# A change to a kernel

A Trainium2 kernel in raw Bass for eight cores. Each change is traced through the code before it is run; then its result is given, and at the end why.

## The inputs

From the reference program:

~~~python
kernel_name = 'mk_prb_d1_jaxref_1024_d8624e'
def setup_inputs(seed: int = 0):
    np.random.seed(seed)
    _w = jnp.asarray
    def _L0_attn_setup():
        import jax, jax.numpy as jnp
        import numpy as np
        B, S, D, H = (2, 2048, 1024, 16)
        HD = D // H
        key = jax.random.key(seed)
        ks = jax.random.split(key, 5)
        return {'x': jax.random.normal(ks[0], (B, S, D), dtype=jnp.float32), 'qkv_w': jax.random.normal(ks[1], (3 * D, D), dtype=jnp.float32) * (1.0 / np.sqrt(D)), 'qkv_b': jax.random.normal(ks[2], (3 * D,), dtype=jnp.float32) * 0.02, 'proj_w': jax.random.normal(ks[3], (D, D), dtype=jnp.float32) * (1.0 / np.sqrt(D)), 'proj_b': jax.random.normal(ks[4], (D,), dtype=jnp.float32) * 0.02}
    _L0_attn_in = _L0_attn_setup()
    def _L0_ffn_setup():
        import jax, jax.numpy as jnp
        import numpy as np
        B, T, D = (2, 2048, 1024)
        E, K, FF = (8, 2, 4096)
        def _reference_tuple_inner(x, gate_w, gate_b, w1, b1, w2, b2):
            n_experts = w1.shape[0]
            gate_logits = x @ gate_w + gate_b
            topk_vals, topk_idx = jax.lax.top_k(gate_logits, K)
            topk_w = jax.nn.softmax(topk_vals, axis=-1)
            onehot = jax.nn.one_hot(topk_idx, n_experts, dtype=x.dtype)
            comb = jnp.sum(onehot * topk_w[..., None], axis=2)
            h = jax.nn.gelu(jnp.einsum('btd,edf->ebtf', x, w1) + b1[:, None, None, :], approximate=False)
            y = jnp.einsum('ebtf,efd->ebtd', h, w2) + b2[:, None, None, :]
            output = jnp.einsum('ebtd,bte->btd', y, comb)
            expert_counts = jnp.sum(onehot, axis=(0, 1, 2)).astype(jnp.float32)
            return (output, gate_logits, topk_idx, expert_counts)
        key = jax.random.key(seed)
        ks = jax.random.split(key, 4)
        scale = 0.02
        return {'x': jax.random.normal(ks[0], (B, T, D), jnp.float32), 'gate_w': jax.random.normal(ks[1], (D, E), jnp.float32) * scale, 'gate_b': jnp.zeros((E,), jnp.float32), 'w1': jax.random.normal(ks[2], (E, D, FF), jnp.float32) * scale, 'b1': jnp.zeros((E, FF), jnp.float32), 'w2': jax.random.normal(ks[3], (E, FF, D), jnp.float32) * scale, 'b2': jnp.zeros((E, D), jnp.float32)}
    _L0_ffn_in = _L0_ffn_setup()
    _d = {
        "L0_attn_x": _L0_attn_in["x"],
        "L0_attn_qkv_w": _L0_attn_in["qkv_w"],
        "L0_attn_qkv_b": _L0_attn_in["qkv_b"],
        "L0_attn_proj_w": _L0_attn_in["proj_w"],
        "L0_attn_proj_b": _L0_attn_in["proj_b"],
        "L0_ffn_gate_w": _L0_ffn_in["gate_w"],
        "L0_ffn_gate_b": _L0_ffn_in["gate_b"],
        "L0_ffn_w1": _L0_ffn_in["w1"],
        "L0_ffn_b1": _L0_ffn_in["b1"],
        "L0_ffn_w2": _L0_ffn_in["w2"],
        "L0_ffn_b2": _L0_ffn_in["b2"],
    }
    _x0 = _d["L0_attn_x"]
    _d["L0_attn_x"] = jax.random.normal(jax.random.fold_in(jax.random.key(seed), 1), (8, 2048, 1024), dtype=_x0.dtype)
    del _x0
    return _d
~~~

## The kernel

This version passes the check below. Parts that the changes do not touch are left out, as marked.

~~~python
import numpy as np
import concourse.bass as bass
import concourse.mybir as mybir
from concourse.bass_utils import run_bass_kernel_spmd
F32 = mybir.dt.float32
BF16 = mybir.dt.bfloat16
U8 = mybir.dt.uint8
AF = mybir.ActivationFunctionType
ALU = mybir.AluOpType
AX = mybir.AxisListType
S = 2048
DM = 1024
H = 16
E = 8
FF = 4096
NT = 16
ND = 8
NFT = 32
QC = 512
NQC = S // QC
BT = 256
NB = 2 * S // BT + E - 1
NCK = 16
NALT = 4
LAG = 3
NU = 1024
NS1 = 512
LEAD = 28
NXR = 4
NPR = 8
AVLAG = (6, 6, 6, 5, 5, 5, 5, 4, 4, 4, 4, 3, 3, 3, 3, 3)
def build_program():
    nc = bass.Bass("TRN2", target_bir_lowering=False)
    d_x = nc.dram_tensor("x", [S, DM], F32, kind="ExternalInput").ap()
    d_wqk = nc.dram_tensor("wqk", [8, 128, 2048], F32, kind="ExternalInput").ap()
    d_wv = nc.dram_tensor("wv", [2, 128, 4096], F32, kind="ExternalInput").ap()
    d_proj = nc.dram_tensor("proj", [128, 8192], F32, kind="ExternalInput").ap()
    d_gw = nc.dram_tensor("gw", [128, 64], F32, kind="ExternalInput").ap()
    d_we = [[nc.dram_tensor(f"w{k + 1}_{c}", [E * 128, 2048], F32, kind="ExternalInput").ap()
             for k in range(2)] for c in range(NCK)]
    d_b2 = nc.dram_tensor("b2", [8, 1024], F32, kind="ExternalInput").ap()
    d_qkvb = nc.dram_tensor("qkvb", [128, 16], F32, kind="ExternalInput").ap()
    d_projb = nc.dram_tensor("projb", [1, 1024], F32, kind="ExternalInput").ap()
    d_gateb = nc.dram_tensor("gateb", [128, 8], F32, kind="ExternalInput").ap()
    d_b1r = nc.dram_tensor("b1r", [E * 128, NFT], F32, kind="ExternalInput").ap()
    d_bv = nc.dram_tensor("bv", [128, 8], F32, kind="ExternalInput").ap()
    d_cbf = nc.dram_tensor("cbf", [128, 384], BF16, kind="ExternalInput").ap()
    d_cf = nc.dram_tensor("cf", [128, 112], F32, kind="ExternalInput").ap()
    d_y = nc.dram_tensor("y", [S, DM], F32, kind="ExternalOutput").ap()
    d_xd = nc.dram_tensor("xd", [NB * BT, DM], BF16).ap()
    d_ys = nc.dram_tensor("ys", [NB * BT, DM], BF16).ap()
    d_x1 = nc.dram_tensor("x1", [S, DM], F32).ap()
    sb = nc.alloc_sbuf_tensor
    cbf = sb("cbf_sb", [128, 384], BF16)
    ident, upper, ones128 = cbf[:, 0:128], cbf[:, 128:256], cbf[:, 256:384]
    cf = sb("cf_sb", [128, 112], F32)
    c_prio, c_low, c_step = cf[:, 0:8], cf[:, 8:72], cf[:, 72:80]
    c_blk, c_row = cf[:, 80:80 + NB], cf[:, 104:105]
    qkvb = sb("qkvb_sb", [128, 16], F32)
    gatebbc = sb("gatebbc_sb", [128, 8], F32)
    b2x = sb("b2x", [10, 1024], BF16)
    gwbf = sb("gwbf", [128, 64], BF16)
    bvbf = sb("bvbf", [128, 8], BF16)
    combT = sb("combT", [10, S], BF16)
    cols = sb("cols", [128, 28], F32)
    rz4 = [cols[:, 4 * i:4 * i + 4] for i in range(2)]
    epscol = cols[:, 16:17]
    mqparts = [sb(f"mqparts{i}", [128, 32], F32) for i in range(2)]
    mqbf = [sb(f"mqbf{i}", [128, 8], BF16) for i in range(2)]
    mqT = [sb(f"mqT{i}", [8, 128], BF16) for i in range(2)]
    combbf = sb("combbf", [128, NT, E], BF16)
    G3 = [128, NT, E]
    wts = sb("wts", [128, 2 * NT], F32)
    wt1, wt2 = wts[:, 0:NT], wts[:, NT:2 * NT]
    p1 = sb("p1", [128, NT], mybir.dt.uint32)
    p2 = sb("p2", [128, NT], mybir.dt.uint32)
    widx = sb("widx", [128, NB], mybir.dt.uint32)
    nidx = sb("nidx", [128, NB], mybir.dt.uint32)
    nidx2 = sb("nidx2", [128, NB], mybir.dt.uint32)
    b1k = [sb(f"b1k{i}", [128, NFT], F32) for i in range(2)]
    K = 1024
    arena = nc.alloc_sbuf_tensor("arena", [128, 198 * K], U8)
    abase = nc.lookup_mloc(arena).addr
    def at(name, shape, dtype, off):
        return nc.alloc_sbuf_tensor_at(name, shape, dtype, offset=abase + off)
    xnT = at("xnT", [128, ND * S], BF16, 0)
    v_sb = at("v_sb", [128, 16 * 16 * 65], BF16, 32 * K)
    q0, q1, k0, k1 = ([at(f"{n}_{i}", [128, S], BF16, (65 + 16 * i + 4 * j) * K) for i in range(3)]
                      for j, n in enumerate(("q0", "q1", "k0", "k1")))
    wqkbf = [at(f"wqkbf{i}", [128, 2048], BF16, 113 * K + i * 4 * K) for i in range(2)]
    prob = [at(f"prob{i}", [128, QC], BF16, 121 * K + i * K) for i in range(NPR)]
    aot = [at(f"aot{i}", [128, S], BF16, 129 * K + i * 4 * K) for i in range(2)]
    aoutT = at("aoutT", [128, ND * S], BF16, 140 * K)
    stg = [at(f"stg{i}", [128, 1024], F32, 172 * K + i * 4 * K) for i in range(4)]
    xring = [at(f"xring{i}", [128, 1024], F32, (81, 85, 89, 129)[i] * K) for i in range(NXR)]
    xsq = at("xsq", [128, 1024], F32, 93 * K)
    wvbf = at("wvbf", [128, 8192], BF16, 97 * K)
    b2f32 = at("b2f32", [8, 1024], F32, 121 * K)
    zero = at("zero", [128, 1024], BF16, 137 * K + 512)
    gwf = at("gwf", [128, 64], F32, 127 * K)
    bvf = at("bvf", [128, 8], F32, 127 * K + 256)
    xntok = at("xntok", [128, NT * DM], BF16, 140 * K)
    RT = 192 * K
    gl, oh1, oh2, rt, pos, car, rin = (at(n, G3, F32, RT + i * 512) for i, n in
                                       enumerate(("gl", "oh1", "oh2", "rt", "pos", "car", "rin")))
    hot = at("hot", G3, BF16, RT + 3584)
    gm = at("gm", [128, 6 * NT], F32, RT + 3840)
    gm1, gm2, gmx, gex, fp1, fp2 = (gm[:, i * NT:(i + 1) * NT] for i in range(6))
    rsm = at("rsm", [128, 128], F32, RT + 4224)
    n_e, nb_e, st_e, end_e = (rsm[:, 8 * i:8 * i + 8] for i in range(4))
    be = rsm[:, 32:32 + NB]
    fwidx = rsm[:, 80:80 + NB]
    r64 = at("r64", [128, 64], F32, RT + 4736)
    rbe = at("rbe", [128, NB * 8], F32, RT + 4992)
    projb = at("projb", [1, 1024], F32, 188 * K)
    rowc = at("rowc", [1, 1024], F32, 172 * K)
    rowhl = at("rowhl", [1, 2048], BF16, 176 * K)
    projbf = at("projbf", [128, 8192], BF16, 65 * K)
    xin = [at(f"xin{i}", [128, 1024], F32, 97 * K + i * 4 * K) for i in range(2)]
    x1o = [at(f"x1o{i}", [128, 1024], F32, 105 * K + i * 4 * K) for i in range(2)]
    CKO = [0, 8, 16, 24, 113, 81, 89, 121, 32, 40, 48, 56, 129, 65, 73, 97]
    wck = [at(f"wck{c}", [128, 4096], BF16, CKO[c] * K) for c in range(NCK)]
    wodd = [at(f"wodd{c}", [128, 4096], BF16, (105, 140, 148, 156)[c] * K) for c in range(NALT)]
    def chunk(b, c):
        return wodd[c] if c < NALT and b % 2 == 1 else wck[c]
    xl = [at(f"xl{i}", [128, 1024], BF16, 180 * K + i * 2 * K) for i in range(4)]
    hb = [at(f"hb{i}", [128, BT], BF16, 188 * K + i * 512) for i in range(4)]
    yo = [at(f"yo{i}", [128, 1024], BF16, 164 * K + i * 2 * K) for i in range(4)]
    xT = [at(f"xT{i}", [128, ND * BT], BF16, 172 * K + i * 4 * K) for i in range(2)]
    xf = [at(f"xf{i}", [128, 1024], F32, 32 * K + i * 4 * K) for i in range(3)]
    yf = [at(f"yf{i}", [128, 2048], BF16, 44 * K + i * 4 * K) for i in range(3)]
    ff1 = [at(f"ff1{i}", [128, 1024], F32, 0 + i * 4 * K) for i in range(2)]
    fout = [at(f"fout{i}", [128, 1024], F32, 8 * K + i * 4 * K) for i in range(2)]
    pg = [nc.alloc_psum_tensor(f"pg{i}", [128, 1024], F32) for i in range(4)]
    pgb = [pg[i][:, :].bitcast(BF16) for i in range(4)]
    def half(i, hh):
        return pg[i][:, hh * 512: (hh + 1) * 512]
    names = (
        "pre pre_cast memset cast ns nm sq va iv r xn ln_tr ln_ev v_mm v_ev g_mm route expd "
        "rk_mm comb ct_tr ct_ev qk_mm qk_ev s1_mm red mqb mq_tr mq_ev s2_mm exp av_mm rz av_ev "
        "at_tr at_ev rc_mm rowc rowd pj_mm pj_ev zero disp xt_tr xt_ev f1_mm gelu f2_mm "
        "ev_act ev_dve fsum fadd"
    ).split()
    sm = {n: nc.alloc_semaphore("s_" + n) for n in names}
    def sems(name, n):
        return [nc.alloc_semaphore(f"s_{name}{i}") for i in range(n)]
    s_x, s_stg, s_mq, s_xin, s_x1 = sems("x", NXR), sems("stg", 4), sems("mq", 4), sems("xin", 2), sems("x1", 2)
    s_w, s_wodd, s_b1, s_xl, s_ys = sems("w", NCK), sems("wodd", NALT), sems("b1", 2), sems("xl", 4), sems("ys", 4)
    s_xf, s_yf, s_out = sems("xf", 3), sems("yf", 3), sems("out", 2)
    xnT_r = xnT[:, :].rearrange("p (d t) -> p d t", d=ND)
    xntok_r = xntok[:, :].rearrange("p (t c) -> p t c", t=NT)
    v_ap = v_sb[:, :].rearrange("p (k h c) -> p k h c", k=16, c=65)
    aot_r = [a[:, :].rearrange("p (t c) -> p t c", t=NT) for a in aot]
    xT_r = [a[:, :].rearrange("p (d t) -> p d t", d=ND) for a in xT]
    LNC = [(8, 9, 10, 11, 13, 14), (20, 21, 22, 23, 24, 25)]
    def per_tile(a):
        return a.unsqueeze(2).to_broadcast(G3)
    def per_expert(a):
        return a.unsqueeze(1).to_broadcast(G3)
    N_QK = 8
    N_PJ = N_QK + 16
    N_END = N_PJ + 8
    M = half(3, 1)
    Mb = pgb[3][:, 1024:2048]
    vbank = [half(2, 0), half(2, 1), half(0, 1), half(1, 1)]
    def v_groups(tt):
        def upto(t):
            return min(3 * (t - 4), 2 * t) if 5 <= t < NT else 0 if t < 5 else 2 * NT
        return range(upto(tt - 1), upto(tt))
    def av_units(u):
        return [a for a in range(max(0, u - 6), min(NU, u - 2)) if a + AVLAG[a % 16] == u]
    def s1_step(u):
        n = u // 2 + LEAD
        return n if u % 2 == 0 and u < NU and n < NS1 else None
    def mq_chunk(u):
        return (u + 20) // 32 if u % 32 == 12 and (u + 20) // 32 < 32 else None
    R_HOT, R_GAP, R_RANK, R_COPY, R_END = 13, 14, 20, 22, 68
    def sync_program(e):
# ... lines 179 to 182 left out
        def load(src):
            nonlocal n
            if n >= 4:
                e.wait_ge(sm["cast"], n - 3)
            e.dma_start(stg[n % 4][:, :], src).then_inc(s_stg[n % 4], 16)
            n += 1
        def load_wv(k):
            load(d_wv[k // 4][:, (k % 4) * 1024:(k % 4 + 1) * 1024])
        def load_wqk(q):
            for k in range(2):
                load(d_wqk[q][:, k * 1024:(k + 1) * 1024])
        def load_proj(k):
            load(d_proj[:, k * 1024:(k + 1) * 1024])
        for tt in range(NT):
# ... lines 197 to 226 left out
        for i in range(4, 8):
            load_proj(i)
        e.wait_ge(sm["rowc"], 4)
        for i in range(2):
            e.dma_start(b2x[8 + i:9 + i, :], rowhl[0:1, i * 1024:(i + 1) * 1024]
                        ).then_inc(sm["rowd"], 16)
        for tt in range(NT):
            if tt >= 2:
                e.wait_ge(sm["pj_ev"], tt - 1)
            e.dma_start(xin[tt % 2][:, :], d_x[tt * 128:(tt + 1) * 128, :]).then_inc(s_xin[tt % 2], 16)
            if tt >= 1:
                e.wait_ge(sm["pj_ev"], tt)
                e.dma_start(d_x1[(tt - 1) * 128:tt * 128, :], x1o[(tt - 1) % 2][:, :]
                            ).then_inc(s_x1[(tt - 1) % 2], 16)
        e.wait_ge(sm["pj_ev"], NT)
        e.dma_start(d_x1[(NT - 1) * 128:NT * 128, :], x1o[(NT - 1) % 2][:, :]
                    ).then_inc(s_x1[(NT - 1) % 2], 16)
        def load_block(b):
            for tk in range(2):
                j = 2 * b + tk
                if j >= 4:
                    e.wait_ge(sm["xt_tr"], j - 3)
                e.dma_start(xl[j % 4][:, :], d_xd[j * 128:(j + 1) * 128, :]).then_inc(s_xl[j % 4], 16)
        e.wait_ge(sm["disp"], 16 * 2 * NT)
        load_block(0)
        for b in range(NB):
            if b + 1 < NB:
                load_block(b + 1)
            for tk, ev in enumerate(("ev_dve", "ev_act")):
                j = 2 * b + tk
                e.wait_ge(sm[ev], b + 1)
                e.dma_start(d_ys[j * 128:(j + 1) * 128, :], yo[j % 4][:, :]).then_inc(s_ys[j % 4], 16)
        for i in range(2):
            e.wait_ge(s_x1[i], 16 * (NT // 2))
        for tt in range(NT):
# ... lines 262 to 273 left out
    def tensor_program(e):
        e.wait_ge(sm["pre"], 128)
        def v_group(v):
            tt, nh = divmod(v, 2)
            e.wait_ge(sm["cast"], 4 * (nh + 1))
            e.wait_ge(sm["ln_ev"], tt + 1)
            if v >= 4:
                e.wait_ge(sm["v_ev"], v - 3)
            for dt in range(ND):
                ins = e.matmul(vbank[v % 4], xnT_r[:, dt, tt * 128:(tt + 1) * 128],
                               wvbf[:, nh * 4096 + dt * 512:nh * 4096 + (dt + 1) * 512],
                               start=(dt == 0), stop=(dt == ND - 1))
            ins.then_inc(sm["v_mm"])
        def gate(tt):
            e.wait_ge(sm["ln_ev"], tt + 1)
            for dt in range(ND):
                ins = e.matmul(half(3, 0)[:, tt * 8:tt * 8 + 8], xnT_r[:, dt, tt * 128:(tt + 1) * 128],
                               gwbf[:, dt * 8:(dt + 1) * 8],
                               start=(dt == 0), stop=(dt == ND - 1))
            ins.then_inc(sm["g_mm"])
        e.wait_ge(sm["pre_cast"], 3)
        for tt in range(NT):
# ... lines 296 to 298 left out
            for dt in range(ND):
                ins = e.transpose(pgb[tt % 2][:, dt * 128:(dt + 1) * 128],
                                  xntok_r[:, tt, dt * 128:(dt + 1) * 128], ident)
            ins.then_inc(sm["ln_tr"])
            if tt >= 1:
                gate(tt - 1)
# ... lines 305 to 309 left out
        def qk(q, g, dt, bank):
            which, n4 = divmod(g, 4)
            if g == 0 and dt == 0:
                e.wait_ge(sm["cast"], N_QK + 2 * q + 2)
            ins = e.matmul(bank, wqkbf[q % 2][:, dt * 256 + which * 128:dt * 256 + which * 128 + 128],
                           xnT_r[:, dt, n4 * 512:(n4 + 1) * 512], start=(dt == 0), stop=(dt == ND - 1))
            if dt == ND - 1:
                ins.then_inc(sm["qk_mm"])
        def s1(n):
            q, qt, kn = n // 64, n % 64 // 4, n % 4
            if n % 64 == 0:
                e.wait_ge(sm["qk_ev"], 16 * (q + 1))
            if n >= 2:
                e.wait_ge(sm["red"], n - 1)
            e.matmul(half(n % 2, 0), q0[q % 3][0:64, qt * 128:(qt + 1) * 128],
                     k0[q % 3][0:64, kn * 512:(kn + 1) * 512], start=True, stop=True)
            e.matmul(half(n % 2, 1), q1[q % 3][64:128, qt * 128:(qt + 1) * 128],
                     k1[q % 3][64:128, kn * 512:(kn + 1) * 512], start=True, stop=True
                     ).then_inc(sm["s1_mm"])
        def mq(k):
            e.wait_ge(sm["mqb"], k + 1)
            e.transpose(Mb[0:8, 0:128], mqbf[k % 2][:, :], ident).then_inc(sm["mq_tr"])
        def s2(u):
            q, qc, h, kt = u // 128, u % 128 // 32, u % 32 // 16, u % 16
            if u % 128 == 0:
                e.wait_ge(sm["memset"], 8 + 4 * min(q, 2))
            if u % 32 == 0:
                e.wait_ge(s_mq[qc], 128 * (q + 1))
            if u >= 2:
                e.wait_ge(sm["exp"], u - 1)
            kk, qq, rows = (k0, q0, 65) if h == 0 else (k1, q1, 128)
            e.matmul(half(2, u % 2), kk[q % 3][0:rows, kt * 128:(kt + 1) * 128],
                     qq[q % 3][0:rows, qc * QC:(qc + 1) * QC], start=True, stop=True
                     ).then_inc(sm["s2_mm"])
        def av(u):
            q, h, kt, g = u // 128, u % 32 // 16, u % 16, u // 16
            if kt == 0 and g >= 1:
                e.wait_ge(sm["av_ev"], g)
            e.wait_ge(sm["exp"], u + 1)
            vo = (kt * 16 + 2 * q + h) * 65
            for qt in range(4):
                ins = e.matmul(half(3, 0)[:, qt * 65:qt * 65 + 65], prob[u % NPR][:, qt * 128:(qt + 1) * 128],
                               v_sb[:, vo:vo + 65], start=(kt == 0 and qt == 0), stop=(kt == 15),
                               skip_group_check=True)
            ins.then_inc(sm["av_mm"])
        def at_turn(q, blk):
            e.wait_ge(sm["av_ev"], 8 * q + 4 * blk + 4)
            for j in range(8):
                ins = e.transpose(Mb[:, j * 128:(j + 1) * 128], aot_r[q % 2][:, blk * 8 + j, :], ident)
            ins.then_inc(sm["at_tr"])
        e.wait_ge(sm["v_ev"], 2 * NT)
        for g in range(8):
# ... lines 362 to 365 left out
            if g == 5:
                e.wait_ge(sm["route"], R_HOT)
                hot_f = hot[:, :, :].rearrange("p t e -> p (t e)")
                e.matmul(half(3, 0)[:, 0:128], upper, hot_f, start=True, stop=True).then_inc(sm["rk_mm"])
                e.matmul(half(3, 1)[:, 0:128], ones128, hot_f, start=True, stop=True).then_inc(sm["rk_mm"])
        for n in range(LEAD):
            s1(n)
# ... lines 373 to 381 left out
        for u in range(NU):
# ... lines 383 to 388 left out
            if q < 8 and u % 16 < 8:
                if u % 16 == 0:
                    if u % 32 == 16 and mq_chunk(u - 4) is not None:
                        e.wait_ge(sm["mq_ev"], mq_chunk(u - 4) + 1)
                    elif u % 128 in (32, 64) and u >= 128:
                        e.wait_ge(sm["at_ev"], 2 * (u // 128 - 1) + u % 128 // 32)
                    elif u == 0:
                        e.wait_ge(sm["mq_ev"], 1)
                qk(q, u % 128 // 16, u % 16, M)
            if u % 16 == 12:
                if q < 8:
                    e.wait_ge(sm["qk_ev"], 16 * q + 2 * (u % 128 // 16 + 1))
                elif u % 32 == 12:
                    e.wait_ge(sm["at_ev"], (u // 128 - 1) * 2 + (0 if u % 128 < 32 else 1 if u % 128 < 64 else 2))
                elif u % 128 in (28, 60, 124) and mq_chunk(u - 16) is not None:
                    e.wait_ge(sm["mq_ev"], mq_chunk(u - 16) + 1)
# ... lines 405 to 408 left out
                if u == 7 * 128 + 92:
                    e.wait_ge(sm["red"], NS1)
                    for blk in range(2):
                        for j in range(8):
                            ins = e.transpose(pgb[1][0:8, blk * 1024 + j * 128:blk * 1024 + (j + 1) * 128],
                                              combbf[:, blk * 8 + j, :], ident)
                        ins.then_inc(sm["ct_tr"])
                if u == 7 * 128 + 124:
                    at_turn(7, 0)
        e.wait_ge(sm["cast"], N_END)
        for hh in range(2):
            for dti in range(ND):
                ins = e.matmul(half(0, hh)[0:1, :], bvbf[:, dti:dti + 1],
                               projbf[:, dti * 1024 + hh * 512:dti * 1024 + hh * 512 + 512],
                               start=(dti == 0), stop=(dti == ND - 1))
        ins.then_inc(sm["rc_mm"])
        for u in range(NU, NU + 6):
            for a in av_units(u):
                av(a)
        e.wait_ge(sm["at_ev"], 15)
        at_turn(7, 1)
        e.wait_ge(sm["ct_ev"], 2)
        e.wait_ge(sm["exp"], NU)
        e.wait_ge(sm["at_ev"], 16)
        for tt in range(NT):
            if tt >= 2:
                e.wait_ge(sm["pj_ev"], tt - 1)
            for hh in range(2):
                po = half(1 + tt % 2, hh)
                for dti in range(ND):
                    e.matmul(po, aoutT[:, dti * 2048 + tt * 128:dti * 2048 + (tt + 1) * 128],
                             projbf[:, dti * 1024 + hh * 512:dti * 1024 + hh * 512 + 512],
                             start=(dti == 0), stop=False)
                if tt == 0 and hh == 0:
                    e.wait_ge(sm["rowd"], 32)
                ins = e.matmul(po, combT[:, tt * 128:(tt + 1) * 128], b2x[:, hh * 512:(hh + 1) * 512],
                               start=False, stop=True)
            ins.then_inc(sm["pj_mm"])
        def transpose_block(b):
            for tk in range(2):
                j = 2 * b + tk
                e.wait_ge(s_xl[j % 4], 16 * (j // 4 + 1))
                if j >= 2:
                    e.wait_ge(sm["xt_ev"], j - 1)
                for dt in range(ND):
                    ins = e.transpose(pgb[1][:, tk * 1024 + dt * 128:tk * 1024 + (dt + 1) * 128],
                                      xl[j % 4][:, dt * 128:(dt + 1) * 128], ident)
                ins.then_inc(sm["xt_tr"])
        e.wait_ge(sm["rowc"], 4)
        e.wait_ge(sm["pj_ev"], NT)
        e.wait_ge(sm["av_ev"], 64)
        transpose_block(0)
        for s in range(NB * NFT + LAG):
            if s < NB * NFT:
                b, ft = divmod(s, NFT)
                if ft == 0:
                    e.wait_ge(sm["xt_ev"], 2 * b + 2)
                if ft % 2 == 0:
                    c = ft // 2
                    if c < NALT and b % 2 == 1:
                        e.wait_ge(s_wodd[c], 32 * (b // 2 + 1))
                    elif c < NALT:
                        e.wait_ge(s_w[c], 32 * (b // 2 + 1))
                    else:
                        e.wait_ge(s_w[c], 32 * (b + 1))
                if s >= 2:
                    e.wait_ge(sm["gelu"], s - 1)
                for dt in range(ND):
                    ins = e.matmul(half(0, s % 2)[:, 0:BT],
                                   chunk(b, ft // 2)[:, (ft % 2) * 1024 + dt * 128:(ft % 2) * 1024 + (dt + 1) * 128],
                                   xT_r[b % 2][:, dt, :], start=(dt == 0), stop=(dt == ND - 1))
                ins.then_inc(sm["f1_mm"])
                if ft == 16 and b + 1 < NB:
                    transpose_block(b + 1)
            if s >= LAG:
                b, ft = divmod(s - LAG, NFT)
                e.wait_ge(sm["gelu"], s - LAG + 1)
                if ft == 0 and b >= 1:
                    e.wait_ge(sm["ev_dve"], b)
                    e.wait_ge(sm["ev_act"], b)
                w2 = 2048 + (ft % 2) * 1024
                for tk in range(2):
                    for hh in range(2):
                        ins = e.matmul(half(2 + tk, hh), hb[(s - LAG) % 4][:, tk * 128:(tk + 1) * 128],
                                       chunk(b, ft // 2)[:, w2 + hh * 512:w2 + hh * 512 + 512],
                                       start=(ft == 0), stop=(ft == NFT - 1))
                if ft % 2 == 1:
                    ins.then_inc(sm["f2_mm"])
    def scalar_program(e):
        e.wait_ge(sm["memset"], 4)
        e.wait_ge(sm["pre"], 128)
        def v_evict(v):
            tt, nh = divmod(v, 2)
            e.wait_ge(sm["v_mm"], v + 1)
            e.activation(v_ap[:, tt, nh * 8:(nh + 1) * 8, 0:64],
                         vbank[v % 4].rearrange("p (h c) -> p h c", h=8),
                         AF.Identity, bias=0.0, scale=1.0).then_inc(sm["v_ev"])
        for tt in range(NT + 2):
            if tt < NT:
                cNS, cNM, cS2, cR, cVA, cIV = (cols[:, j:j + 1] for j in LNC[tt % 2])
                e.wait_ge(sm["ns"], tt + 1)
                e.activation(cNM, cNS, AF.Identity, bias=0.0, scale=1.0 / DM).then_inc(sm["nm"])
                e.wait_ge(sm["nm"], tt + 1)
                e.activation(xsq[:, :], xring[tt % NXR][:, :], AF.Square, bias=cNM, scale=1.0,
                             accum_out=cS2).then_inc(sm["sq"])
                e.wait_ge(sm["sq"], tt + 1)
                e.activation(cVA, cS2, AF.Identity, bias=epscol, scale=1.0 / DM).then_inc(sm["va"])
            if 1 <= tt <= NT:
                cNS, cNM, cS2, cR, cVA, cIV = (cols[:, j:j + 1] for j in LNC[(tt - 1) % 2])
                e.wait_ge(sm["iv"], tt)
                e.activation(cR, cIV, AF.Sqrt, bias=0.0, scale=1.0).then_inc(sm["r"])
            for v in v_groups(tt - 2):
                v_evict(v)
            if tt >= 2:
                e.wait_ge(sm["ln_tr"], tt - 1)
                e.activation(xnT_r[:, :, (tt - 2) * 128:(tt - 1) * 128],
                             pgb[tt % 2][:, 0:1024].rearrange("p (d c) -> p d c", d=ND),
                             AF.Identity, bias=0.0, scale=1.0).then_inc(sm["ln_ev"])
        e.dma_start(d_xd.rearrange("(b p) c -> p b c", p=128),
                    zero[:, :].unsqueeze(1).to_broadcast([128, NB * BT // 128, DM])).then_inc(sm["zero"], 16)
        for v in v_groups(NT):
            v_evict(v)
        def qk_evict(q, g, bank):
            which, n4 = divmod(g, 4)
            e.wait_ge(sm["qk_mm"], 8 * q + g + 1)
            for h, dst in enumerate(((q0, q1), (k0, k1))[which]):
                e.activation(dst[q % 3][64 * h:64 * h + 64, n4 * 512:(n4 + 1) * 512],
                             bank[64 * h:64 * h + 64, :], AF.Identity,
                             bias=qkvb[64 * h:64 * h + 64, which * 8 + q:which * 8 + q + 1], scale=1.0
                             ).then_inc(sm["qk_ev"])
        def mq_evict(k):
            e.wait_ge(sm["mq_tr"], k + 1)
            if k >= 2:
                e.wait_ge(s_mq[(k - 2) % 4], 128 * ((k - 2) // 4 + 1))
            e.activation(mqT[k % 2][:, :], Mb[0:8, 0:128], AF.Identity, bias=0.0, scale=1.0
                         ).then_inc(sm["mq_ev"])
        def at_evict(q, blk):
            e.wait_ge(sm["at_tr"], 2 * q + blk + 1)
            if q == 0 and blk == 0:
                e.wait_ge(sm["disp"], 16 * 2 * NT)
            e.activation(aoutT[:, q * 2048 + blk * 1024:q * 2048 + (blk + 1) * 1024], Mb,
                         AF.Identity, bias=0.0, scale=1.0).then_inc(sm["at_ev"])
        for g in range(8):
            qk_evict(0, g, half(2, g % 2))
            if g == 1:
                e.wait_ge(sm["route"], R_GAP)
                e.activation(gex, gmx, AF.Exp, bias=0.0, scale=1.0).then_inc(sm["expd"])
        for g in range(8):
            if g == 5:
                mq_evict(0)
            qk_evict(1, g, half(2, g % 2))
        for u in range(NU):
            e.wait_ge(sm["s2_mm"], u + 1)
            if u >= NPR:
                e.wait_ge(sm["av_mm"], u - NPR + 1)
            e.activation(prob[u % NPR][:, :], half(2, u % 2), AF.Exp, bias=0.0, scale=1.0 / 8.0
                         ).then_inc(sm["exp"])
            q = u // 128 + 2
            if q < 8 and u % 16 == 8:
                qk_evict(q, u % 128 // 16, M)
            if u % 16 == 13:
                if mq_chunk(u - 1) is not None:
                    mq_evict(mq_chunk(u - 1))
                if u % 128 in (29, 61) and u >= 128:
                    at_evict(u // 128 - 1, u % 128 // 32)
                if u == 7 * 128 + 93:
                    for blk in range(2):
                        e.wait_ge(sm["ct_tr"], blk + 1)
                        e.activation(combT[0:8, blk * 1024:(blk + 1) * 1024],
                                     pgb[1][0:8, blk * 1024:(blk + 1) * 1024],
                                     AF.Identity, bias=0.0, scale=1.0).then_inc(sm["ct_ev"])
                if u == 7 * 128 + 125:
                    at_evict(7, 0)
        at_evict(7, 1)
        for s in range(NB * NFT + LAG):
            if s < NB * NFT:
                b, ft = divmod(s, NFT)
                if ft == 0:
                    e.wait_ge(s_b1[b % 2], 16 * (b // 2 + 1))
                e.wait_ge(sm["f1_mm"], s + 1)
                e.activation(hb[s % 4][:, :], half(0, s % 2)[:, 0:BT], AF.Gelu,
                             bias=b1k[b % 2][:, ft:ft + 1], scale=1.0).then_inc(sm["gelu"])
            if s >= LAG and (s - LAG) % NFT == NFT - 1:
                b = (s - LAG) // NFT
                j = 2 * b + 1
                e.wait_ge(sm["f2_mm"], 16 * (b + 1))
                if b >= 2:
                    e.wait_ge(s_ys[j % 4], 16 * (j // 4))
                e.activation(yo[j % 4][:, :], pg[3][:, :], AF.Identity, bias=0.0, scale=1.0
                             ).then_inc(sm["ev_act"])
    def route_tokens(e):
        n = 0
        def done(ins):
            nonlocal n
            n += 1
            ins.then_inc(sm["route"])
        def ready():
            if n >= 1:
                e.wait_ge(sm["route"], n)
        e.wait_ge(sm["g_mm"], NT)
        ready()
        done(e.tensor_tensor(gl[:, :, :], half(3, 0)[:, 0:128].rearrange("p (t e) -> p t e", e=E),
                             per_expert(gatebbc[:, :]), ALU.add))
        yield
# ... lines 613 to 669 left out
        for tt in range(1, NT):
# ... lines 671 to 741 left out
        for oh, fp, pp in ((oh1, fp1, p1), (oh2, fp2, p2)):
# ... lines 743 to 751 left out
    def vector_program(e):
# ... lines 753 to 757 left out
        def cast(dst):
            nonlocal n
            e.wait_ge(s_stg[n % 4], 16 * (n // 4 + 1))
            e.tensor_copy(dst, stg[n % 4][:, :]).then_inc(sm["cast"])
            n += 1
        def cast_wqk(q, k):
            if q >= 2 and k == 0:
                e.wait_ge(sm["qk_mm"], 8 * (q - 1))
            cast(wqkbf[q % 2][:, k * 1024:(k + 1) * 1024])
        for tt in range(NT + 1):
# ... lines 768 to 801 left out
        def normalize(g):
# ... lines 803 to 809 left out
            if q >= 2:
                e.wait_ge(sm["at_tr"], 2 * (q - 1))
            e.tensor_tensor(aot_r[q % 2][:, qc * 4:qc * 4 + 4, h * 64:h * 64 + 64], acc[:, :, 0:64],
                            rz4[g % 2].unsqueeze(2).to_broadcast([128, 4, 64]), ALU.mult
# ... lines 814 to 821 left out
        for u in range(NU + 6):
            if s1_step(u) is not None:
                reduce(s1_step(u))
            if u < R_END - R_COPY:
                next(route)
            if u >= 18 and u % 16 == 2:
                normalize((u - 18) // 16)
            q = u // 128 + 3
            if q < 8 and u % 128 in (60, 62):
                cast_wqk(q, (u % 128 - 60) // 2)
            if u >= 7 * 128 + 76 and (u - 76) % 6 == 2 and n < N_END:
                k = n - N_PJ
                if k == 0:
                    e.wait_ge(sm["s2_mm"], 7 * 128)
                cast(projbf[:, k * 1024:(k + 1) * 1024])
        assert n == N_END and sum(1 for _ in route) == 0, n
        e.wait_ge(sm["rc_mm"], 1)
        e.tensor_tensor(rowc[:, :], pg[0][0:1, :], projb[:, :], ALU.add).then_inc(sm["rowc"])
        e.wait_ge(sm["rowc"], 1)
        e.tensor_copy(rowhl[:, 0:1024], rowc[:, :]).then_inc(sm["rowc"])
        e.wait_ge(sm["rowc"], 2)
        e.tensor_tensor(rowc[:, :], rowc[:, :], rowhl[:, 0:1024], ALU.subtract).then_inc(sm["rowc"])
        e.wait_ge(sm["rowc"], 3)
        e.tensor_copy(rowhl[:, 1024:2048], rowc[:, :]).then_inc(sm["rowc"])
        for tt in range(NT):
            e.wait_ge(sm["pj_mm"], tt + 1)
            e.wait_ge(s_xin[tt % 2], 16 * (tt // 2 + 1))
            if tt >= 2:
                e.wait_ge(s_x1[tt % 2], 16 * (tt // 2))
            e.tensor_tensor(x1o[tt % 2][:, :], pg[1 + tt % 2][:, :], xin[tt % 2][:, :], ALU.add
                            ).then_inc(sm["pj_ev"])
        def spread_block(b):
            for tk in range(2):
                e.wait_ge(sm["xt_tr"], 2 * b + tk + 1)
                e.tensor_copy(xT_r[b % 2][:, :, tk * 128:(tk + 1) * 128],
                              pgb[1][:, tk * 1024:(tk + 1) * 1024].rearrange("p (d c) -> p d c", d=ND)
                              ).then_inc(sm["xt_ev"])
        spread_block(0)
        for b in range(NB):
            if b + 1 < NB:
                spread_block(b + 1)
            j = 2 * b
            e.wait_ge(sm["f2_mm"], 16 * (b + 1))
            if b >= 2:
                e.wait_ge(s_ys[j % 4], 16 * (j // 4))
            e.tensor_copy(yo[j % 4][:, :], pg[2][:, :]).then_inc(sm["ev_dve"])
        for tt in range(NT):
            e.wait_ge(s_yf[tt % 3], 32 * (tt // 3 + 1))
            e.wait_ge(s_xf[tt % 3], 16 * (tt // 3 + 1))
            e.scalar_tensor_tensor(ff1[tt % 2][:, :], yf[tt % 3][:, 0:1024], wt1[:, tt:tt + 1],
                                   xf[tt % 3][:, :], ALU.mult, ALU.add).then_inc(sm["fsum"])
# ... lines 873 to 877 left out
    def gpsimd_program(e):
        filled = 0
        def fill(dst, value):
            nonlocal filled
            if filled >= 1:
                e.wait_ge(sm["memset"], filled)
            e.memset(dst, value).then_inc(sm["memset"])
            filled += 1
        fill(epscol, 1e-5)
        fill(zero[:, :], 0.0)
        fill(v_ap[:, :, :, 64:65], 1.0)
        fill(combT[:, :], 1.0)
        for i in range(3):
            if i == 1:
                e.wait_ge(sm["xn"], NT)
                e.wait_ge(sm["sq"], NT)
            if i == 2:
                e.wait_ge(sm["v_mm"], 2 * NT)
            fill(q1[i][0:64, :], 0.0)
            fill(k1[i][0:64, :], 0.0)
            fill(k0[i][64:65, :], 1.0)
            fill(k1[i][0:1, :], 1.0)
        e.wait_ge(sm["route"], R_END)
        e.wait_ge(sm["zero"], 16)
        for tt in range(NT):
            for pp in (p1, p2):
                e.indirect_dma_start(d_xd, bass.IndirectOffsetOnAxis(ap=pp[:, tt:tt + 1], axis=0),
                                     xntok_r[:, tt, :], None).then_inc(sm["disp"], 16)
        last = e.to_reg(E * 128 - 1)
        def fetch(b, c):
            if c < NALT:
                idx, sem = nidx2, s_wodd[c] if b % 2 == 1 else s_w[c]
            else:
                idx, sem = nidx, s_w[c]
            for k in range(2):
                e.indirect_dma_start(chunk(b, c)[:, k * 2048:(k + 1) * 2048], None, d_we[c][k],
                                     bass.IndirectOffsetOnAxis(ap=idx[:, b:b + 1], axis=0),
                                     bounds_check=last, oob_is_err=False).then_inc(sem, 16)
        for b in range(NB):
            if b >= 2:
                e.wait_ge(sm["gelu"], NFT * (b - 1))
            e.indirect_dma_start(b1k[b % 2][:, :], None, d_b1r,
                                 bass.IndirectOffsetOnAxis(ap=widx[:, b:b + 1], axis=0)
                                 ).then_inc(s_b1[b % 2], 16)
            for c in range(NCK):
                if c < NALT and b >= 2:
                    e.wait_ge(sm["f2_mm"], 16 * (b - 2) + c + 1)
                elif c >= NALT and b >= 1:
                    e.wait_ge(sm["f2_mm"], 16 * (b - 1) + c + 1)
                elif b == 0 and c == 0:
                    e.wait_ge(sm["qk_mm"], 64)
                elif c == 5:
                    e.wait_ge(sm["s2_mm"], NU)
                elif c == 7:
                    e.wait_ge(sm["av_mm"], NU)
                elif c == 12:
                    e.wait_ge(sm["at_tr"], 16)
                elif c == 13:
                    e.wait_ge(sm["pj_mm"], NT)
                elif c == 15:
                    for i in range(2):
                        e.wait_ge(s_x1[i], 16 * (NT // 2))
                fetch(b, c)
        for i in range(4):
            e.wait_ge(s_ys[i], 16 * ((2 * NB - i + 3) // 4))
        for tt in range(NT):
            if tt >= 3:
                e.wait_ge(sm["fadd"], tt - 2)
            for i, pp in enumerate((p1, p2)):
                e.indirect_dma_start(yf[tt % 3][:, i * 1024:(i + 1) * 1024], None, d_ys,
                                     bass.IndirectOffsetOnAxis(ap=pp[:, tt:tt + 1], axis=0)
                                     ).then_inc(s_yf[tt % 3], 16)
    with nc.Block() as blk:
# ... lines 951 to 956 left out
def _host_prep(inputs):
# ... lines 958 to 963 left out
    w1 = np.asarray(inputs["L0_ffn_w1"], dtype=np.float32)
    b1 = np.asarray(inputs["L0_ffn_b1"], dtype=np.float32)
    w2 = np.asarray(inputs["L0_ffn_w2"], dtype=np.float32)
    b2 = np.asarray(inputs["L0_ffn_b2"], dtype=np.float32)
# ... lines 968 to 1000 left out
def kernel(**inputs):
    x = np.asarray(inputs["L0_attn_x"], dtype=np.float32)
    shared = _host_prep(inputs)
    nc = build_program()
    in_maps = []
    for core in range(8):
        m = dict(shared)
        m["x"] = np.ascontiguousarray(x[core])
        in_maps.append(m)
    res = run_bass_kernel_spmd(nc, in_maps, core_ids=list(range(8)))
    return np.stack([r["y"] for r in res.results], axis=0)
~~~

## The check

Each version is built for the chip and then run in the instruction-level simulator with its race detector on. The run must end, and the outputs must be finite and agree with the reference within bounds. A version can fail by a data race, a semaphore race, a deadlock, NaN or inf, wrong values, a read of memory that it has not written, or a refusal by the build. The simulator fills memory that was never written with NaN and refuses most reads of bytes that still belong to an earlier tile.

## Change 1, to the kernel above

~~~diff
--- before.py
+++ after.py
@@ -22,7 +22,9 @@
 NB = 2 * S // BT + E - 1
 NCK = 16
 NALT = 4
-LAG = 3
+LAG = 5
+NF1 = 4
+NHB = 8
 NU = 1024
 NS1 = 512
 LEAD = 28
@@ -77,7 +79,6 @@
     widx = sb("widx", [128, NB], mybir.dt.uint32)
     nidx = sb("nidx", [128, NB], mybir.dt.uint32)
     nidx2 = sb("nidx2", [128, NB], mybir.dt.uint32)
-    b1k = [sb(f"b1k{i}", [128, NFT], F32) for i in range(2)]
     K = 1024
     arena = nc.alloc_sbuf_tensor("arena", [128, 198 * K], U8)
     abase = nc.lookup_mloc(arena).addr
@@ -124,9 +125,10 @@
     def chunk(b, c):
         return wodd[c] if c < NALT and b % 2 == 1 else wck[c]
     xl = [at(f"xl{i}", [128, 1024], BF16, 180 * K + i * 2 * K) for i in range(4)]
-    hb = [at(f"hb{i}", [128, BT], BF16, 188 * K + i * 512) for i in range(4)]
+    hb = [at(f"hb{i}", [128, BT], BF16, 188 * K + i * 512) for i in range(NHB)]
     yo = [at(f"yo{i}", [128, 1024], BF16, 164 * K + i * 2 * K) for i in range(4)]
     xT = [at(f"xT{i}", [128, ND * BT], BF16, 172 * K + i * 4 * K) for i in range(2)]
+    b1k = at("b1k", [128, NB * NFT], F32, 192 * K)
     xf = [at(f"xf{i}", [128, 1024], F32, 32 * K + i * 4 * K) for i in range(3)]
     yf = [at(f"yf{i}", [128, 2048], BF16, 44 * K + i * 4 * K) for i in range(3)]
     ff1 = [at(f"ff1{i}", [128, 1024], F32, 0 + i * 4 * K) for i in range(2)]
@@ -135,17 +137,18 @@
     pgb = [pg[i][:, :].bitcast(BF16) for i in range(4)]
     def half(i, hh):
         return pg[i][:, hh * 512: (hh + 1) * 512]
+    f1 = [half(0, i % 2)[:, i // 2 * BT:(i // 2 + 1) * BT] for i in range(NF1)]
     names = (
         "pre pre_cast memset cast ns nm sq va iv r xn ln_tr ln_ev v_mm v_ev g_mm route expd "
         "rk_mm comb ct_tr ct_ev qk_mm qk_ev s1_mm red mqb mq_tr mq_ev s2_mm exp av_mm rz av_ev "
-        "at_tr at_ev rc_mm rowc rowd pj_mm pj_ev zero disp xt_tr xt_ev f1_mm gelu f2_mm "
+        "at_tr at_ev rc_mm rowc rowd b1 pj_mm pj_ev zero disp xt_tr xt_ev f1_mm gelu f2_mm "
         "ev_act ev_dve fsum fadd"
     ).split()
     sm = {n: nc.alloc_semaphore("s_" + n) for n in names}
     def sems(name, n):
         return [nc.alloc_semaphore(f"s_{name}{i}") for i in range(n)]
     s_x, s_stg, s_mq, s_xin, s_x1 = sems("x", NXR), sems("stg", 4), sems("mq", 4), sems("xin", 2), sems("x1", 2)
-    s_w, s_wodd, s_b1, s_xl, s_ys = sems("w", NCK), sems("wodd", NALT), sems("b1", 2), sems("xl", 4), sems("ys", 4)
+    s_w, s_wodd, s_xl, s_ys = sems("w", NCK), sems("wodd", NALT), sems("xl", 4), sems("ys", 4)
     s_xf, s_yf, s_out = sems("xf", 3), sems("yf", 3), sems("out", 2)
     xnT_r = xnT[:, :].rearrange("p (d t) -> p d t", d=ND)
     xntok_r = xntok[:, :].rearrange("p (t c) -> p t c", t=NT)
@@ -471,10 +474,10 @@
                         e.wait_ge(s_w[c], 32 * (b // 2 + 1))
                     else:
                         e.wait_ge(s_w[c], 32 * (b + 1))
-                if s >= 2:
-                    e.wait_ge(sm["gelu"], s - 1)
+                if s >= NF1:
+                    e.wait_ge(sm["gelu"], s - NF1 + 1)
                 for dt in range(ND):
-                    ins = e.matmul(half(0, s % 2)[:, 0:BT],
+                    ins = e.matmul(f1[s % NF1],
                                    chunk(b, ft // 2)[:, (ft % 2) * 1024 + dt * 128:(ft % 2) * 1024 + (dt + 1) * 128],
                                    xT_r[b % 2][:, dt, :], start=(dt == 0), stop=(dt == ND - 1))
                 ins.then_inc(sm["f1_mm"])
@@ -489,7 +492,7 @@
                 w2 = 2048 + (ft % 2) * 1024
                 for tk in range(2):
                     for hh in range(2):
-                        ins = e.matmul(half(2 + tk, hh), hb[(s - LAG) % 4][:, tk * 128:(tk + 1) * 128],
+                        ins = e.matmul(half(2 + tk, hh), hb[(s - LAG) % NHB][:, tk * 128:(tk + 1) * 128],
                                        chunk(b, ft // 2)[:, w2 + hh * 512:w2 + hh * 512 + 512],
                                        start=(ft == 0), stop=(ft == NFT - 1))
                 if ft % 2 == 1:
@@ -583,11 +586,11 @@
         for s in range(NB * NFT + LAG):
             if s < NB * NFT:
                 b, ft = divmod(s, NFT)
-                if ft == 0:
-                    e.wait_ge(s_b1[b % 2], 16 * (b // 2 + 1))
+                if s == 0:
+                    e.wait_ge(sm["b1"], 16 * NB)
                 e.wait_ge(sm["f1_mm"], s + 1)
-                e.activation(hb[s % 4][:, :], half(0, s % 2)[:, 0:BT], AF.Gelu,
-                             bias=b1k[b % 2][:, ft:ft + 1], scale=1.0).then_inc(sm["gelu"])
+                e.activation(hb[s % NHB][:, :], f1[s % NF1], AF.Gelu,
+                             bias=b1k[:, s:s + 1], scale=1.0).then_inc(sm["gelu"])
             if s >= LAG and (s - LAG) % NFT == NFT - 1:
                 b = (s - LAG) // NFT
                 j = 2 * b + 1
@@ -900,7 +903,8 @@
         e.wait_ge(sm["route"], R_END)
         e.wait_ge(sm["zero"], 16)
         for tt in range(NT):
-            for pp in (p1, p2):
+            for i, pp in enumerate((p1, p2)):
+                e.wait_ge(sm["exp"], 48 + 5 * tt + 2 * i)
                 e.indirect_dma_start(d_xd, bass.IndirectOffsetOnAxis(ap=pp[:, tt:tt + 1], axis=0),
                                      xntok_r[:, tt, :], None).then_inc(sm["disp"], 16)
         last = e.to_reg(E * 128 - 1)
@@ -914,18 +918,20 @@
                                      bass.IndirectOffsetOnAxis(ap=idx[:, b:b + 1], axis=0),
                                      bounds_check=last, oob_is_err=False).then_inc(sem, 16)
         for b in range(NB):
-            if b >= 2:
-                e.wait_ge(sm["gelu"], NFT * (b - 1))
-            e.indirect_dma_start(b1k[b % 2][:, :], None, d_b1r,
+            e.wait_ge(sm["exp"], 144 + 3 * b)
+            e.indirect_dma_start(b1k[:, b * NFT:(b + 1) * NFT], None, d_b1r,
                                  bass.IndirectOffsetOnAxis(ap=widx[:, b:b + 1], axis=0)
-                                 ).then_inc(s_b1[b % 2], 16)
+                                 ).then_inc(sm["b1"], 16)
+        for b in range(NB):
             for c in range(NCK):
                 if c < NALT and b >= 2:
-                    e.wait_ge(sm["f2_mm"], 16 * (b - 2) + c + 1)
+                    e.wait_ge(sm["f2_mm"], 16 * (b - 1) + c)
                 elif c >= NALT and b >= 1:
                     e.wait_ge(sm["f2_mm"], 16 * (b - 1) + c + 1)
-                elif b == 0 and c == 0:
-                    e.wait_ge(sm["qk_mm"], 64)
+                elif b == 0 and c < 5:
+                    if c == 0:
+                        e.wait_ge(sm["qk_mm"], 64)
+                    e.wait_ge(sm["exp"], 800 + 16 * c)
                 elif c == 5:
                     e.wait_ge(sm["s2_mm"], NU)
                 elif c == 7:
~~~

### Trace

1. Hunks in order.
 - `LAG` goes 3 to 5; `NF1 = 4` and `NHB = 8` are new.
 - The two `b1k` tensors [128,32] are removed.
 - `hb` grows to 8 slots of 512 B from 188K.
 - One `b1k` [128, 736] F32 is placed at 192K.
 - `f1` is a list of four 256-column views of `half(0, i % 2)`.
 - Semaphore `b1` replaces `s_b1`.
 - The PE wait becomes `gelu >= s - NF1 + 1`; f1 outputs and `hb` slots are renamed.
 - ACT waits once for `b1` and uses `b1k[:, s:s + 1]` as bias.
 - GpSimd gains `exp` waits in dispatch, a separate b1 fetch loop, a changed `f2_mm` wait for `c < NALT`, and `exp` waits for the first five chunks.

2. Space. `hb` covers 188K to 192K (8 * 512 = 4096 B). NB is 16 + 7 = 23, so `b1k` takes 736 * 4 = 2944 B, from 192K to 192K + 2944. The arena ends at 198K. Both fit.

3. Who else owns 188K to 192K? `projb` (one partition, 4 KiB) does. Its reader is the DVE add that writes `rowc`. PE waits for `rowc >= 4` before block 0, and the first gelu waits for `f1_mm`, so the wider `hb` is ordered after that read. `stg` and `xl` end at 188K.

4. Who owns the bytes of `b1k`? `gl`, `oh1`, `oh2`, `rt`, `pos` and the first 384 B of `car` (RT + 2560 onwards). `rin`, `hot` and `gm` lie above 2944. The GpSimd loop follows `e.wait_ge(sm["route"], R_END)`, and the routing steps increment `route`. Part of `route_tokens` is left out, so whether any step touches these bytes after count 68 cannot be read; the printed lines give no sign of it.

5. b1 data. 23 DMAs of 16 give 368, and ACT waits for `16 * NB` = 368 before its first gelu. A wait for the full total cannot be met by a subset. Column s = 32b + ft lies in slice b, so s = 0, 100 (b 3, ft 4) and 735 (b 22, ft 31) read the right bias. `widx` was already read after `R_END`. A [128,1] SBUF bias is legal on ACT.

6. Can the new `exp` waits hang? Dispatch tops out at 48 + 75 + 2 = 125. ACT waits for `disp` at u = 157, after exp has reached 158. The b1 loop needs at most 144 + 66 = 210, when the dispatch wait is already past. Chunks 0 to 4 of block 0 need 800 to 864; nothing in the attention loop needs those chunks. Without a cycle, these waits only delay.

7. Branch order in the chunk loop. For b = 0, c = 0..4 enters the new branch, and c = 0 still waits for `qk_mm` 64. c = 5, 7, 12, 13 and 15 keep their branches. For b = 1, c < 4 has no wait, but c = 13 and 15 of block 0 came earlier on the queue, with `pj_mm` and `s_x1`, and so free 105K and 140K to 164K.

8. `16 * (b - 1) + c`: for b = 2, c = 0 it needs 16, which b = 1, c = 15 already needed. c = 3 needs 19, reached at PE step 32 + 5 + 5 = 42, whose f1 is ft 10, chunk 5 of block 1, already fetched. Removing the gelu wait for b1 buffers leaves no reuse behind, since each block has its own slice. The old reader of `wck[0]` in block 0 finished at count 1, so the wait is stronger than needed.

9. LAG = 5 against the fetch chain. Chunk 15 of block 2 needs f2_mm 32, issued at s = 63 + 5 = 68; f1 there is block 2, ft 4, chunk 2, fetched earlier. At s = 37, f1 is issued before the wait for `ev_act` 1, and ACT evicts after gelu 36, whose f1 came at step 36. No cycle. The final s = 740 does f2 of 735.

10. `hb` reuse: gelu s writes slot s % 8, last read by f2 of s - 8 at PE step s - 3. ACT waits for `f1_mm >= s + 1`, from step s. The Trainium skill's TensorE page says matmuls start and complete in program order, so that read is finished.

11. f1 bytes: PE step s writes `f1[s % 4]` after `gelu >= s - 3`, so gelu 0..s-4 are done. For s = 4, slot 0 waits for gelu 0. By bytes there is no overlap.

12. f1 banks. `half(0, i % 2)[:, i // 2 * BT:...]` puts f1[0] and f1[2] in bank half(0,0), columns 0–255 and 256–511, and f1[1] and f1[3] in half(0,1). At s = 2 the test `if s >= NF1` adds no wait; f2 does not run until s = 5. So f1 2 writes half(0,0) while gelu 0 may still read half(0,0). The removed wait, `gelu >= s - 1`, had forced gelu 0 to finish first.

13. Does another wait order them in steady state? At s = 100, PE has waited for gelu >= 97, meaning 0..96 complete; the f2 of step 99 waited for gelu >= 99 - 5 + 1 = 95. Gelu 98 reads f1[2], bank half(0,0), and step 100 writes f1[0] in the same bank, on all four quadrants. `transpose_block` waits on `xt_ev` and `s_xl`, and the `ev_act` wait at ft = 0 comes once a block. Nothing orders gelu 98 before the matmuls of 100.

14. Does that matter when the columns are disjoint? The Trainium skill's PSUM page says a TensorE write and a ScalarE read of one bank and quadrant at once raise a collision whether or not the bytes coincide, and asks for guarding by bank, not by address. The `start` of f1 100 clears only bits, and group 98 is already closed, so the numbers themselves are safe.

15. Is an overlap in time likely? A step holds about 8 * 256 + 4 * 512 columns, and a 256-column gelu takes near 0.5 µs, so steady state usually leaves a gap. At the start, s = 0..4 has no f2; the first Gelu may need a table load of a few µs, and f1 2 starts about one f1 after f1 0. There the overlap is plausible.

16. Weighing: indices, buffers, semaphore totals and progress all close. The fault that stays open is the same-bank access of PE and ACT on `half(0, s % 2)`, two steps apart with no wait between them. If the detector judges only bytes, the version passes; if it judges banks, it reports a conflict at the first f1 steps. The forecast is a PSUM bank conflict, held with moderate confidence.

Verdict before the run: it fails with a data race (chance of passing: 43 in 100).

### Result

The version failed with a data race.

~~~text
PsumBankConflict: PSUM bank conflict (core 0): Activation READ(pg0) and the earlier PE WRITE(pg0) both use PSUM bank 0, partitions 0-31, and nothing orders them: the earlier instruction is PE instruction #7690 and engine Activation is only synchronized with PE instructions through #7674.
Prior Instruction I-11552 :  PE Matmult out=[dt.float32@pg0_set+256:[[1024, 128], [1, 256]]] in=[dt.bfloat16@xT0_141_set+1792:[[2048, 128], [1, 256]], dt.bfloat16@wck1_106_set+896:[[4096, 128], [1, 128]]] start_tensor_calc=False stop_tensor_calc=True tile_size=(128, 128) tile_position=(0, 0)  update:S[s_f1_mm]++1
Current Instruction I-26321 : ACT Activation out=[dt.bfloat16@hb0_129_set:[[256, 128], [1, 256]]] in=[dt.float32@pg0_set:[[1024, 128], [1, 256]], dt.float32@b1k_143_set:[[736, 128], [1, 1]], 1, 0] func=ActivationFunctionType.Gelu  update:S[s_gelu]++1
~~~

## Trying a fix

Step 12 found it. PE #7690 is sixteen matmuls past #7674, so it ends f1 2 at `pg0` column 256, unordered with gelu 0 at column 0. `half(0,1)` has the same fault. Both banks need pairwise hand-over, which keeps four slots; the other six banks are taken.

~~~diff
--- before.py
+++ after.py
@@ -138,5 +138,5 @@
     def half(i, hh):
         return pg[i][:, hh * 512: (hh + 1) * 512]
-    f1 = [half(0, i % 2)[:, i // 2 * BT:(i // 2 + 1) * BT] for i in range(NF1)]
+    f1 = [half(0, i // 2)[:, i % 2 * BT:(i % 2 + 1) * BT] for i in range(NF1)]
     names = (
         "pre pre_cast memset cast ns nm sq va iv r xn ln_tr ln_ev v_mm v_ev g_mm route expd "
@@ -475,6 +475,6 @@
                     else:
                         e.wait_ge(s_w[c], 32 * (b + 1))
-                if s >= NF1:
-                    e.wait_ge(sm["gelu"], s - NF1 + 1)
+                if s >= NF1 and s % 2 == 0:
+                    e.wait_ge(sm["gelu"], s - 2)
                 for dt in range(ND):
                     ins = e.matmul(f1[s % NF1],
@@ -589,5 +589,5 @@
                 if s == 0:
                     e.wait_ge(sm["b1"], 16 * NB)
-                e.wait_ge(sm["f1_mm"], s + 1)
+                e.wait_ge(sm["f1_mm"], s + 2 - s % 2)
                 e.activation(hb[s % NHB][:, :], f1[s % NF1], AF.Gelu,
                              bias=b1k[:, s:s + 1], scale=1.0).then_inc(sm["gelu"])
~~~

Steps s and s + 1 share a bank. An even gelu waits for both writes, and the next pair in that bank waits for both gelus. The new risk is a cycle: gelu 36 needs f1 37, but PE issues that before its `ev_act` wait, and both use chunk 2. NB * NFT is even, so the last pair is complete. A left-out user of the `b1k` bytes could still show. Chance of passing: 88 in 100.

The patched version passed the check.

The pass confirms that pairwise hand-over orders both f1 banks; the patched version was not run on a chip. The patch cures the fault: four slots, `LAG = 5` and `NHB = 8` stay. It gives up some slack: an even gelu waits for the next f1, and at even s PE needs gelu s - 3 finished, where the change asked for s - 4. No printed line shows another place to mend.

## Why change 1 failed

The rule comes from the message and the Trainium skill's PSUM page: guard by bank × quadrant, not by address. Before the change, `e.wait_ge(sm["gelu"], s - 1)` held each f1 back until the last gelu on the same bank was done. That page says an overlap in time raises an error and returns wrong reads even with disjoint columns, so a chip is exposed (not run).

The trace in hindsight. The forecast of a failure was right. Steps 12 and 13 decided it: they name the unordered pair at the start and the same gap in steady state.

Step 14 is false in "so the numbers themselves are safe". The accumulation bits are harmless there, but the PSUM page it cites says that colliding readers mostly get wrong data.

The result settles step 16's doubt, "If the detector judges only bytes": banks are judged. Step 15's timing does not matter to the checker, which objects to missing order. Step 4 rests partly on left-out `route_tokens` lines; the patched version keeps `b1k` at 192K and passed. The other counts (19 at step 42, 125, 210, s = 740) recompute.

To carry over. When a change adds matmul output slots by splitting a PSUM bank by columns and loosens the reuse wait, check that every PE write and every read or write by another engine that share a bank and a 32-partition quadrant are ordered one way or the other, not only those on the same columns. The patch needs both directions: the next pair of writes waits for the gelus of the last pair in that bank, and an even gelu waits for the write of its neighbour.
